# A change to a kernel

A Trainium2 kernel in raw Bass. Each change is traced through the code before it is run; then its result is given, and at the end why.

## The inputs

The reference program's inputs, by name, type and shape:

~~~text
x: float32 [16, 256, 256]
ctx_1024: float32 [16, 256, 256]
L0_xattn_gamma_media: float32 [256]
L0_xattn_beta_media: float32 [256]
L0_xattn_gamma_lat: float32 [256]
L0_xattn_beta_lat: float32 [256]
L0_xattn_Wq: float32 [256, 1024]
L0_xattn_bq: float32 [1024]
L0_xattn_Wkv: float32 [256, 2048]
L0_xattn_bkv: float32 [2048]
L0_xattn_Wo: float32 [1024, 256]
L0_xattn_bo: float32 [256]
L0_ffn_W1: float32 [1024, 256]
L0_ffn_b1: float32 [1024]
L0_ffn_W2: float32 [256, 1024]
L0_ffn_b2: float32 [256]
L0_ffn_scale: float32 []
L1_xattn_Wq_w: float32 [256, 256]
L1_xattn_Wq_b: float32 [256]
L1_xattn_Wk_w: float32 [256, 256]
L1_xattn_Wk_b: float32 [256]
L1_xattn_Wv_w: float32 [256, 256]
L1_xattn_Wv_b: float32 [256]
L1_ffn_Wg: float32 [8, 256, 256]
L1_ffn_Wu: float32 [8, 256, 256]
L1_ffn_Wd: float32 [8, 256, 256]
L1_ffn_Wr: float32 [256, 8]
L1_ffn_temperature: float32 [1]
~~~

## The kernel

This version passes the check below. Parts that the changes do not touch are left out, as marked.

~~~python
import concourse.bass as bass
from concourse import mybir
from contextlib import ExitStack
F32 = mybir.dt.float32
F32R = mybir.dt.float32r
ACT = mybir.ActivationFunctionType
ALU = mybir.AluOpType
AX = mybir.AxisListType
P = 128
B = 16
S = 256
D = 256
ST = S // P
DC = D // P
EPS = 1e-5
def f32(ap):
    return ap.bitcast(F32)
class Order:
    def __init__(self, names, first, before=None, step=0, turn=None):
        self.names, self.first, self.before = names, first, before
        self.step, self.turn = step, turn
# ... lines 22 to 25 left out
    def done(self, name, i):
        if name in self.names[:i]:
            return self.at(len(self.names[:i]) - 1 - self.names[:i][::-1].index(name)) + 1
        back = self.before.index_from_end(name)
        return self.at(-back) + 1
    def index_from_end(self, name):
        return self.names[::-1].index(name) + 1
def latent_attention(nc, x, ctx_in, x1, g_media, b_media, g_lat, b_lat, Wq, bq, Wkv, bkv, Wo, bo):
    H = 8
    DH = Wq.shape[1] // H
    INNER = H * DH
    KT = 2 * ST
    SK = KT * P
    QSCALE = float(DH) ** -0.5
    RING = 4
    HALF = INNER // 2
    def slot(h, prev, nxt):
        out = []
        if h + 2 < H or nxt:
            out.append(("K", (h + 2) % H))
        if h > 0 or prev:
            out.append(("O", (h - 1) % H))
        if h % 2 == 0 and (h + 2 < H or nxt):
            out.append(("Q", (h // 2 + 1) % (H // 2)))
        if h < KT:
            out.append(("V", KT + h))
        if h >= H - 2 and nxt:
            out += [("V", 2 * (h - H + 2)), ("V", 2 * (h - H + 2) + 1)]
        return out + [("T", h, 0), ("T", h, 1)]
# ... lines 55 to 68 left out
        def sb(name, shape, dt=F32):
            return ctx.enter_context(nc.sbuf_tensor("a_" + name, shape, dt))
        def pb(name, shape):
            return ctx.enter_context(nc.psum_tensor("a_" + name, shape, F32))
        def sem(name):
            return ctx.enter_context(nc.semaphore("a_" + name))
# ... lines 75 to 82 left out
        bq_raw, bq_s = sb("bq_raw", [P, H]), sb("bq_s", [P, H])
# ... lines 84 to 92 left out
        veps, rstd = sb("veps", [P, 3, ST]), sb("rstd", [P, 3, ST])
# ... lines 94 to 98 left out
        pr = sb("pr", [P, 2, ST, SK])
        pth, ptl = sb("pth", [P, KT, S], F32R), sb("ptl", [P, KT, S], F32R)
        oth, otl = sb("oth", [P, H, S], F32R), sb("otl", [P, H, S], F32R)
        nmax, rsum, rinv = sb("nmax", [P, 2, ST]), sb("rsum", [P, 2, ST]), sb("rinv", [P, 2, ST])
# ... lines 103 to 110 left out
        ring_full, ring_hi, ring_lo = sem("ring_full"), sem("ring_hi"), sem("ring_lo")
        in_x, in_c, in_res = sem("in_x"), sem("in_c"), sem("in_res")
        dve_step, pool_step, took = sem("dve_step"), sem("pool_step"), sem("took")
        var_ready, rstd_ready = sem("var_ready"), sem("rstd_ready")
        ln_ready, lnT_ready, aff_ready, kv_ready = sem("ln_ready"), sem("lnT_ready"), sem("aff_ready"), sem("kv_ready")
# ... lines 116 to 160 left out
            def take(s, value):
                pool.wait_ge(s, value)
                pool.sem_inc(took, 1)
# ... lines 164 to 269 left out
            def take(s, value):
                dve.wait_ge(s, value)
                dve.sem_inc(took, 1)
            def norm_stats(b, k):
                src = (c_in, x_in, x_ln)[k]
                if k == 2:
                    dve.wait_ge(ln_ready, b * 3 + 2)
                else:
                    dve.wait_ge((in_c, in_x)[k], b * 16 + 16)
                for t in range(ST):
                    last = nc.vector.bn_stats(stats[:, k, t, :], src[:, t, :])
                last.then_inc(dve_step, 1)
                take(dve_step, b * 3 + k + 1)
                for t in range(ST):
                    last = nc.vector.bn_aggr(mv[:, k, t, :], stats[:, k, t, :])
                last.then_inc(var_ready, 1)
            def norm_apply(b, k):
                src, dst = ((c_in, c_ln), (x_in, x_ln), (x_ln, x_ln2))[k]
                dve.wait_ge(rstd_ready, b * 3 + k + 1)
                for t in range(ST):
                    last = nc.vector.tensor_scalar(dst[:, t, :], src[:, t, :], mv[:, k, t, 0:1],
                                                   rstd[:, k, t:t + 1], ALU.subtract, ALU.mult)
                last.then_inc(ln_ready, 1)
# ... lines 293 to 498 left out
def ffn_attention_experts(nc, x1, ctxT, out, lora, W1T, b1, W2T, b2, scale, WqT, bq, WkT, bk, WvT, bv, Wg, Wu, Wd, Wr, temp):
    HID = W1T.shape[1]
    HC = HID // P
    E = Wg.shape[0]
    NL = 4
    A4 = D // NL
    GOLDEN_CENTER = 1.0 / 2.718281828459045
    GOLDEN_LOWER = 0.5 - 0.2876820724517809
# ... lines 507 to 525 stand in the diff
    ONLY_DVE = ("Y", "O")
    class Fills(Order):
        def __init__(self, names, first, hi_first, before, step=0, hi_step=0, turn=None):
# ... lines 529 to 539 left out
    with ctx:
        def sb(name, shape, dt=F32):
            return ctx.enter_context(nc.sbuf_tensor("b_" + name, shape, dt))
        def pb(name, shape):
            return ctx.enter_context(nc.psum_tensor("b_" + name, shape, F32))
        def sem(name):
            return ctx.enter_context(nc.semaphore("b_" + name))
        w1h, w1l = sb("w1h", [P, DC, HID], F32R), sb("w1l", [P, DC, HID], F32R)
        w2h, w2l = sb("w2h", [P, HC, D], F32R), sb("w2l", [P, HC, D], F32R)
# ... lines 549 to 558 stand in the diff
        mhalf = sb("mhalf", [P, ST])
        index = sb("index", [P, E])
# ... lines 561 to 567 stand in the diff
        hh, hl = sb("hh", [P, HC, S], F32R), sb("hl", [P, HC, S], F32R)
# ... lines 569 to 589 stand in the diff
        ring_full, ring_hi, ring_lo = sem("ring_full"), sem("ring_hi"), sem("ring_lo")
        x1_in, x1_biased, x2_ready, x2_biased, x3_ready = (
            sem(n) for n in ("x1_in", "x1_biased", "x2_ready", "x2_biased", "x3_ready"))
        ct_in, ct_hi, ct_lo = sem("ct_in"), sem("ct_hi"), sem("ct_lo")
        stats_ready, var_ready, rstd_ready, ln_ready = (
            sem(n) for n in ("stats_ready", "var_ready", "rstd_ready", "ln_ready"))
        odd_ready = sem("odd_ready")
        gel_ready, max_ready = sem("gel_ready"), sem("max_ready")
        gate_full, up_full, silu_done, he_ready, he_hi, he_lo, down_full, acc_ready = (
            sem(n) for n in ("gate_full", "up_full", "silu_done", "he_ready", "he_hi", "he_lo", "down_full", "acc_ready"))
        dist_ready, exps_ready, wts_ready = sem("dist_ready"), sem("exps_ready"), sem("wts_ready")
        route_step = sem("route_step")
        pool_step, took = sem("pool_step"), sem("took")
        out_done = sem("out_done")
# ... lines 604 to 612 left out
        def ln_no(t, which):
            if isinstance(t, int) and t == B - 1:
# ... lines 615 to 624 stand in the diff
        block = ctx.enter_context(nc.Block())
        @block.sync
        def _(sp):
# ... lines 628 to 645 stand in the diff
                        sp.dma_start(even[:], lora[n, 0:2 * NL:2, :].unsqueeze(0).to_broadcast([P, NL, D]))\
                            .then_inc(even_in, 16)
                    if k == CHUNKS // 2:
# ... lines 649 to 654 stand in the diff
            for dst, src in ((b2_b, b2), (bv_b, bv)):
                sp.dma_start(dst[:], src.to_broadcast([P, D])).then_inc(small_in, 16)
# ... lines 657 to 687 stand in the diff
                pool.wait_ge(s, value)
                pool.sem_inc(took, 1)
            nc.gpsimd.memset(ident[:], 0.0).then_inc(pool_step, 1)
            nc.gpsimd.memset(mhalf[:], -0.5).then_inc(pool_step, 1)
# ... lines 692 to 698 left out
            def rstd_of(n, base):
                take(var_ready, n + 1)
                nc.gpsimd.tensor_scalar(veps[:], mv[:, :, 1], EPS, 1.0, ALU.add, ALU.mult).then_inc(pool_step, 1)
                pool.wait_ge(pool_step, base + 1)
                nc.gpsimd.tensor_tensor(rstd[:], veps[:], mhalf[:], ALU.pow).then_inc(rstd_ready, 1)
            def bias_x1(n, l):
# ... lines 705 to 738 stand in the diff
                    rstd_of(ln_no(t, "A"), base + 1)
                    bias_x1(t + 1, ln_no(t, "A"))
# ... lines 741 to 766 stand in the diff
            def silu(i, e):
                act.wait_ge(gate_full, i * E + e + 1)
                nc.scalar.activation(act_e[:, e % 2, :], ps_g[:], ACT.Silu).then_inc(silu_done, 1)
            def hidden_high(i, e):
# ... lines 771 to 777 stand in the diff
                    return
                bank = ring[fills.bank(i, RING)]
# ... lines 780 to 788 left out
                if kind == "H":
# ... lines 790 to 797 left out
                    nc.scalar.activation(hh[:, 2 * n:2 * n + 2, :].rearrange("p c s -> p (c s)"), gel[n % 2],
                                         ACT.Copy).then_inc(ring_hi, 1)
                elif kind in "QK":
                    at, bias = (Q, bq_s) if kind == "Q" else (K, bk_s)
                    for k in range(DC):
# ... lines 803 to 811 stand in the diff
                act.wait_ge(dist_ready, t + 1)
                nc.scalar.activation(wz[:], dist[:], ACT.Exp, scale=-1.0 / 0.1).then_inc(exps_ready, 1)
                nc.scalar.activation(fb[:], dist[:], ACT.Exp, scale=-1.0 / 0.3).then_inc(exps_ready, 1)
# ... lines 815 to 852 stand in the diff
                take(stats_ready, n + 1)
# ... lines 854 to 859 stand in the diff
                                                   ALU.subtract, ALU.mult)
# ... lines 861 to 884 stand in the diff
            def hidden(i, e):
                dve.wait_ge(silu_done, i * E + e + 1)
                dve.wait_ge(up_full, i * E + e + 1)
                nc.vector.tensor_tensor(act_e[:, e % 2, :], act_e[:, e % 2, :], ps_u[:], ALU.mult).then_inc(he_ready, 1)
            def hidden_low(i, e):
                dve.wait_ge(he_hi, i * E + e + 1)
                nc.vector.tensor_tensor(hel[:, e % 2].rearrange("p c s -> p (c s)"), act_e[:, e % 2, :],
                                        f32(heh[:, e % 2]).rearrange("p c s -> p (c s)"), ALU.subtract)\
                    .then_inc(he_lo, 1)
            def weigh(i, e):
# ... lines 895 to 903 stand in the diff
                                                          ALU.mult, ALU.add)
                last.then_inc(acc_ready, 1)
            def low(fills, i, t, experts=False):
                name = fills.names[i]
                kind = name[0]
                bank = ring[fills.bank(i, RING)]
                cd = bank[:].rearrange("p (c d) -> p c d", c=2)
                if kind == "Y":
# ... lines 912 to 918 stand in the diff
                    return
                if kind == "O":
                    dve.wait_ge(ring_full, fills.at(i) + 1)
# ... lines 922 to 941 left out
                elif kind in "QK":
                    at, bias = (Q, bq_s) if kind == "Q" else (K, bk_s)
                    for k in range(DC):
                        last = nc.vector.scalar_tensor_tensor(hl[:, at + k, :], cd[:, k, :], bias[:, k:k + 1],
# ... lines 946 to 952 stand in the diff
                    dve.wait_ge(route_step, t * (ROUTE + 1) + 1)
# ... lines 954 to 956 left out
                else:
                    dh, dl = {"A": (xth[:], xtl[:]), "B": (xth[:], xtl[:]), "C": (xch[:], xcl[:]),
                              "V": (hh[:, V:V + 2, :], hl[:, V:V + 2, :]),
                              "T": (hh[:, PT:PT + 2, :], hl[:, PT:PT + 2, :])}[kind]
                    if kind == "A":
                        nc.vector.tensor_scalar(odd[:], cd[:, :, 2:2 + 4 * NL:2], lscale[:, 0:1], None, ALU.mult)\
# ... lines 963 to 1063 stand in the diff
            def product(out, parts, left_h, left_l, right_h, right_l):
                for n, part in enumerate(parts):
# ... lines 1066 to 1070 left out
            def fill(fills, i, t):
# ... lines 1072 to 1077 left out
                if kind in "ABC":
                    pe.wait_ge(ln_ready, (0 if fills is start else ln_no(t, kind)) + 1)
                    for c in range(DC):
                        for k in range(ST):
# ... lines 1082 to 1088 stand in the diff
                        last = product(cd[:, k, :], range(DC), lambda c: w1h[:, c, cols], lambda c: w1l[:, c, cols],
# ... lines 1090 to 1095 stand in the diff
                                       lambda c: w2h[:, c, :], lambda c: w2l[:, c, :])
                elif kind in "QK":
                    w, (rh, rl) = (0, (xth, xtl)) if kind == "Q" else (1, (cth, ctl))
                    if kind == "Q":
# ... lines 1100 to 1105 stand in the diff
                                       lambda c: rh[:, c, :], lambda c: rl[:, c, :])
                elif kind == "V":
# ... lines 1108 to 1135 left out
            def gate_up(i, e, first=False):
                for w, (ps, full) in enumerate(((ps_g, gate_full), (ps_u, up_full))):
                    if not first:
                        pe.wait_ge(silu_done if w == 0 else he_ready, i * E + e)
                    for k in range(2):
                        cols = slice(k * P, (k + 1) * P)
                        last = product(ps[:, k * S:(k + 1) * S], range(DC), lambda c: weh[:, w, e, c, cols],
                                       lambda c: wel[:, w, e, c, cols], lambda c: xch[:, c, :], lambda c: xcl[:, c, :])
# ... lines 1144 to 1150 stand in the diff
                                   lambda c: hel[:, e % 2, c, q], lambda c: weh[:, 2, e, c, :],
# ... lines 1152 to 1156 left out
            def turn(fills, t, experts, nb, nn):
                i = 0
                for e in range(E):
                    if e + 1 < E and experts:
# ... lines 1161 to 1166 stand in the diff
                        fill(fills, i, t)
# ... lines 1168 to 1196 left out
        WqT=arr(L1_xattn_Wq_w).T, bq1=cols(L1_xattn_Wq_b), WkT=arr(L1_xattn_Wk_w).T, bk1=cols(L1_xattn_Wk_b),
        WvT=arr(L1_xattn_Wv_w).T, bv1=row(L1_xattn_Wv_b), Wg=arr(L1_ffn_Wg), Wu=arr(L1_ffn_Wu), Wd=arr(L1_ffn_Wd),
# ... lines 1199 to 1213 left out
~~~

## The check

Each version is built for the chip and then run in the instruction-level simulator with its race detector on. The run must end, and the outputs must be finite and agree with the reference within bounds. A version can fail by a data race, a semaphore race, a deadlock, NaN or inf, wrong values, a read of memory that it has not written, or a refusal by the build. The simulator fills memory that was never written with NaN and refuses most reads of bytes that still belong to an earlier tile.

## Change 1, to the kernel above

~~~diff
--- before.py
+++ after.py
@@ -507,19 +507,22 @@
     GOLDEN_UPPER = 0.5
     QSCALE = float(D) ** -0.5
     RING = 5
+    STAGES = 3
     def slot(e, nb, nn):
         if e == 0 and nb:
             return [("H", n) for n in range(HC // 2)], []
         if e == 1 and nb:
-            return [("Y",)], [("K",), ("V",)]
+            return [], [("Y",)]
         if e == 2 and nb:
-            return [("B",)], [("Q",)]
+            return [("K",), ("V",)], [("B",)]
         if e == 3 and nb:
-            return [("S",)], ([("A",)] if nn else []) + [("T",)]
+            return [("Q",)], [("S",)]
         if e == 4 and nb:
-            return [("O",)], []
+            return [("T",)] + ([("A",)] if nn else []), [("O",)]
+        if e == 5 and nb:
+            return [], [("C",)]
         if e == 6 and nb:
-            return [("C",)], [("R",)]
+            return [], [("R",)]
         return [], []
     def turn_fills(nb, nn):
         return [f for e in range(E) for part in slot(e, nb, nn) for f in part]
@@ -549,10 +552,9 @@
         wqkvh, wqkvl = sb("wqkvh", [P, 3, DC, D], F32R), sb("wqkvl", [P, 3, DC, D], F32R)
         weh, wel = sb("weh", [P, 3, E, DC, D], F32R), sb("wel", [P, 3, E, DC, D], F32R)
         wrh, wrl = sb("wrh", [P, DC, E], F32R), sb("wrl", [P, DC, E], F32R)
-        wr_raw = sb("wr_raw", [P, DC, E])
-        stage = sb("stage", [P, 2, 2 * D])
+        stage = sb("stage", [P, STAGES, 2 * D])
         even = sb("even", [P, NL, D])
-        b1_s, bq_raw, bq_s, bk_s = sb("b1_s", [P, HC]), sb("bq_raw", [P, DC]), sb("bq_s", [P, DC]), sb("bk_s", [P, DC])
+        b1_s, bq_s, bk_s = sb("b1_s", [P, HC]), sb("bq_s", [P, DC]), sb("bk_s", [P, DC])
         b2_b, bv_b = sb("b2_b", [P, D]), sb("bv_b", [P, D])
         lscale, tinv, thalf = sb("lscale", [P, 1]), sb("tinv", [P, 1]), sb("thalf", [P, 1])
         ident = sb("ident", [P, P])
@@ -561,7 +563,6 @@
         x1_s, x2_s, acc = sb("x1_s", [P, ST, D]), sb("x2_s", [P, ST, D]), sb("acc", [P, ST, D])
         ln = sb("ln", [P, ST, D])
         stats, mv = sb("stats", [P, ST, 6]), sb("mv", [P, ST, 2])
-        veps, rstd = sb("veps", [P, ST]), sb("rstd", [P, ST])
         xth, xtl = sb("xth", [P, DC, S], F32R), sb("xtl", [P, DC, S], F32R)
         xch, xcl = sb("xch", [P, DC, S], F32R), sb("xcl", [P, DC, S], F32R)
         odd = sb("odd", [P, DC, 2 * NL])
@@ -569,21 +570,23 @@
         ct_raw = sb("ct_raw", [P, DC, S])
         cth, ctl = sb("cth", [P, DC, S], F32R), sb("ctl", [P, DC, S], F32R)
         pr = sb("pr", [P, ST, S])
-        lora_t = pr
         gel = [sb("gel", [P, ST * S])[:], pr[:].rearrange("p t s -> p (t s)")]
-        nmax, rsum, rinv = sb("nmax", [P, ST]), sb("rsum", [P, ST]), sb("rinv", [P, ST])
+        rows = sb("rows", [P, 9, ST])
+        veps, rstd, nmax, rsum, rinv, wsum, fsum, none_in, some_in = (rows[:, n, :] for n in range(9))
         act_e = sb("act_e", [P, 2, 2 * S])
         heh, hel = sb("heh", [P, 2, 2, S], F32R), sb("hel", [P, 2, 2, S], F32R)
-        th, sig, dist, near, wz, fb = (sb(n, [P, ST, E]) for n in ("th", "sig", "dist", "near", "wz", "fb"))
+        sig, dist, near, wz, fb = (sb(n, [P, ST, E]) for n in ("sig", "dist", "near", "wz", "fb"))
         top, mask, wts = (sb(n, [P, ST, E]) for n in ("top", "mask", "wts"))
         top_at = sb("top_at", [P, ST, E], mybir.dt.uint32)
         top_f = sb("top_f", [P, ST, 2])
-        wsum, fsum, none_in, some_in = (sb(n, [P, ST]) for n in ("wsum", "fsum", "none_in", "some_in"))
+        wr_raw, bq_raw = mask, none_in
         Q, K, V, PT = 0, 2, 4, 6
         ring = [pb(f"ring{i}", [P, 512]) for i in range(RING)]
         ps_g, ps_u, ps_d = pb("ps_g", [P, 512]), pb("ps_u", [P, 512]), pb("ps_d", [P, 512])
         small_in = sem("small_in")
-        stage_in = [sem(f"stage_in{j}") for j in range(2)]
+        stage_in = [sem(f"stage_in{j}") for j in range(STAGES)]
+        warm_in = [sem(f"warm_in{j}") for j in range(3)]
+        warm_hi, warm_lo = sem("warm_hi"), sem("warm_lo")
         stage_hi, stage_lo, stage_sum = sem("stage_hi"), sem("stage_lo"), sem("stage_sum")
         even_in, even_used, lora_out = sem("even_in"), sem("even_used"), sem("lora_out")
         consts, w_ready = sem("consts"), sem("w_ready")
@@ -615,10 +618,22 @@
                 return 1 + 3 * t + {"B": 0, "C": 1}[which]
             return 1 + t * 3 + {"B": 0, "A": 1, "C": 2}[which]
         CHUNKS = 8
-        PIECES = {4: (0, 1, 2), 5: (3, 4, 5), 6: (6, 7)}
+        PIECES = {(6, 1): (0,), (6, 2): (1,), (7, 0): (2,), (7, 1): (3,)}
+        LATE = {(0, 1): (4,), (0, 2): (5, 6), (1, 1): (7,)}
+        EARLY_PIECES, LATE_PIECES = range(7), range(7, CHUNKS)
+        WARM_SLOT = 4
+        def warm_weight(k):
+            if k < 3:
+                return wqkvh[:, k], wqkvl[:, k]
+            return weh[:, k % 3, k // 3 - 1], wel[:, k % 3, k // 3 - 1]
+        def warm_buffer(k):
+            return (acc[:].rearrange("p t d -> p (t d)"), act_e[:, 0, :], act_e[:, 1, :])[k % 3]
+        def warm_pieces(e):
+            first = 3 + WARM_SLOT * e
+            return range(min(first, WARM), min(first + WARM_SLOT, WARM))
         WARM = 3 * (E + 1)
         def piece_in(n, k):
-            return ((WARM + k % 2) // 2 + n * (CHUNKS // 2) + k // 2 + 1) * 16
+            return (n * len(range(k % STAGES, CHUNKS, STAGES)) + k // STAGES + 1) * 16
         x1_t = x1.rearrange("b (t p) d -> b p t d", p=P)
         out_t = out.rearrange("b (t p) d -> b p t d", p=P)
         ct_t = ctxT.rearrange("b (c p) s -> b p c s", p=P)
@@ -628,18 +643,19 @@
             def take(s, value):
                 sp.wait_ge(s, value)
                 sp.sem_inc(took, 1)
-            def weights_of(n, first):
-                for k in range(CHUNKS):
-                    take(stage_lo, n * CHUNKS + WARM + k - 1)
+            def weights_of(n, first, pieces):
+                for k in pieces:
+                    if k >= STAGES or not first:
+                        take(stage_lo, n * CHUNKS + max(k - STAGES + 1, 0))
                     if k < CHUNKS // 2:
                         src = W1T[k // 2 * P:(k // 2 + 1) * P, k % 2 * 2 * D:(k % 2 + 1) * 2 * D]
-                        dst = stage[:, k % 2, :]
+                        dst = stage[:, k % STAGES, :]
                     else:
                         g = k - CHUNKS // 2
                         src = W2T[g * 2 * P:(g + 1) * 2 * P, :].rearrange("(c p) d -> p c d", p=P)
-                        dst = stage[:, k % 2, :].rearrange("p (c d) -> p c d", c=2)
-                    sp.dma_start(dst, src).then_inc(stage_in[k % 2], 16)
-                    if k == 0:
+                        dst = stage[:, k % STAGES, :].rearrange("p (c d) -> p c d", c=2)
+                    sp.dma_start(dst, src).then_inc(stage_in[k % STAGES], 16)
+                    if k == 1:
                         take(lora_out, n * 16 + 16)
                         if not first:
                             take(even_used, n * 2)
@@ -649,6 +665,8 @@
                         take(even_used, n * 2 + 1)
                         sp.dma_start(even[:], lora[n, 2 * NL:4 * NL:2, :].unsqueeze(0).to_broadcast([P, NL, D]))\
                             .then_inc(even_in, 16)
+                        sp.dma_start(ct_raw[:], ct_t[n]).then_inc(ct_in, 16)
+            sp.sem_inc(out_done, 16)
             sp.dma_start(x1_s[:], x1_t[0]).then_inc(x1_in, 16)
             for dst, src in ((b1_s, b1), (bq_raw, bq), (bk_s, bk)):
                 sp.dma_start(dst[:], src).then_inc(small_in, 16)
@@ -657,31 +675,23 @@
             sp.dma_start(lscale[:], scale.to_broadcast([P, 1])).then_inc(small_in, 16)
             sp.dma_start(tinv[:], temp.to_broadcast([P, 1])).then_inc(small_in, 16)
             sp.dma_start(wr_raw[:], Wr.rearrange("(c p) e -> p c e", p=P)).then_inc(small_in, 16)
-            sp.dma_start(ct_raw[:], ct_t[0]).then_inc(ct_in, 16)
-            for k in range(WARM):
-                if k >= 2:
-                    sp.wait_ge(stage_lo, k - 1)
-                src = (WqT, WkT, WvT)[k] if k < 3 else (Wg, Wu, Wd)[k % 3][k // 3 - 1]
-                sp.dma_start(stage[:, (k + 1) % 2, :].rearrange("p (c d) -> p c d", c=DC),
-                             src.rearrange("(c p) d -> p c d", p=P)).then_inc(stage_in[(k + 1) % 2], 16)
             sp.wait_ge(ln_ready, 1)
             sp.dma_start(lora[0], ln[1:1 + 4 * NL, 0, :]).then_inc(lora_out, 16)
-            weights_of(0, True)
+            weights_of(0, True, range(CHUNKS))
             def turn(fills, t, experts, nb, nn):
                 if experts and nb:
-                    take(ct_lo, t)
-                    sp.dma_start(ct_raw[:], ct_t[t]).then_inc(ct_in, 16)
+                    weights_of(t, False, LATE_PIECES)
                 if nn:
                     take(x2_ready, t + 1)
                     sp.dma_start(x1_s[:], x1_t[t + 1]).then_inc(x1_in, 16)
                     take(ln_ready, ln_no(t, "A") + 1)
                     sp.dma_start(lora[t + 1], ln[1:1 + 4 * NL, 0, :]).then_inc(lora_out, 16)
-                    weights_of(t + 1, False)
+                    weights_of(t + 1, False, EARLY_PIECES)
                 if experts:
-                    take(acc_ready, t * E)
+                    take(acc_ready, t * E + 1)
                     sp.dma_start(out_t[t - 1], acc[:]).then_inc(out_done, 16)
             sections_of(sp, turn)
-            sp.wait_ge(out_done, 16 * B)
+            sp.wait_ge(out_done, 16 * B + 16)
         @block.gpsimd
         def _(pool):
             def take(s, value):
@@ -705,34 +715,57 @@
                 pool.wait_ge(ln_ready, l + 1)
                 nc.gpsimd.tensor_tensor(x1_s[:], x1_s[:], b2_b[:].unsqueeze(1).to_broadcast([P, ST, D]), ALU.add)\
                     .then_inc(x1_biased, 1)
-            def low_rank_2(n, base):
-                for g in range(NL):
+            def low_rank_1(n, base):
+                take(even_in, n * 32 + 16)
+                take(odd_ready, n + 1)
+                for k in range(NL):
+                    for j in range(2):
+                        i = k % 2 * 2 + j
+                        last = nc.gpsimd.tensor_scalar(ct_raw[:, j, :], even[:, i, :], odd[:, k // 2, i:i + 1], 1.0,
+                                                       ALU.mult, ALU.mult)
+                    last.then_inc(pool_step, 1)
+                    pool.wait_ge(pool_step, base + k + 1)
+                    pool.wait_ge(stage_in[k % STAGES], piece_in(n, k))
+                    nc.gpsimd.tensor_tensor(stage[:, k % STAGES, :], stage[:, k % STAGES, :],
+                                            ct_raw[:].rearrange("p c d -> p (c d)"), ALU.add).then_inc(stage_sum, 1)
+                    take(stage_sum, n * 2 * NL + k + 1)
+                pool.sem_inc(even_used, 1)
+            def low_rank_2(n, base, groups):
+                for g in groups:
                     k = NL + g
-                    pool.wait_ge(stage_in[k % 2], piece_in(n, k))
                     if g == 0:
                         pool.wait_ge(even_in, n * 32 + 32)
                         pool.wait_ge(odd_ready, n + 1)
                     for c in range(DC):
                         last = nc.gpsimd.tensor_tensor(
-                            lora_t[:, c, :].rearrange("p (i a) -> p i a", i=NL),
+                            ln[:, c, :].rearrange("p (i a) -> p i a", i=NL),
                             even[:].rearrange("p i (a m) -> p i a m", m=4)[:, :, :, g],
                             odd[:, c, NL:].unsqueeze(2).to_broadcast([P, NL, A4]), ALU.mult)
                     last.then_inc(pool_step, 1)
                     pool.wait_ge(pool_step, base + g + 1)
-                    nc.gpsimd.tensor_tensor(stage[:, k % 2, :], stage[:, k % 2, :],
-                                            lora_t[:].rearrange("p c d -> p (c d)"), ALU.add).then_inc(stage_sum, 1)
+                    pool.wait_ge(stage_in[k % STAGES], piece_in(n, k))
+                    nc.gpsimd.tensor_tensor(stage[:, k % STAGES, :], stage[:, k % STAGES, :],
+                                            ln[:].rearrange("p c d -> p (c d)"), ALU.add).then_inc(stage_sum, 1)
                     pool.wait_ge(stage_sum, n * 2 * NL + NL + g + 1)
-                pool.sem_inc(even_used, 1)
+                if groups[-1] == NL - 1:
+                    pool.sem_inc(even_used, 1)
             rstd_of(0, 2)
             pool.wait_ge(small_in, 16 * 8)
             bias_x1(0, 0)
-            low_rank_2(0, 3)
-            START = 3 + NL
+            low_rank_1(0, 3)
+            pool.wait_ge(ring_full, 1)
+            pool.wait_ge(lora_out, 16)
+            low_rank_2(0, 3 + NL, range(NL))
+            START = 3 + 2 * NL
+            LATE_G = 2
             def turn(fills, t, experts, nb, nn):
-                base = START + t * (3 + NL)
+                base = START + t * (3 + 2 * NL) - (LATE_G if experts else 0)
+                if nb and experts:
+                    low_rank_2(t, base - (NL - LATE_G), range(NL - LATE_G, NL))
+                    base = base + LATE_G
                 if nb:
                     rstd_of(ln_no(t, "B"), base)
-                    take(ln_ready, ln_no(t, "B") + 1)
+                    pool.wait_ge(ln_ready, ln_no(t, "B") + 1)
                     nc.gpsimd.tensor_tensor(x2_s[:], x2_s[:], bv_b[:].unsqueeze(1).to_broadcast([P, ST, D]),
                                             ALU.add).then_inc(x2_biased, 1)
                 if nn:
@@ -741,26 +774,37 @@
                 if nb:
                     rstd_of(ln_no(t, "C"), base + (2 if nn else 1))
                 if nn:
-                    low_rank_2(t + 1, base + 3)
+                    take(ct_lo, t + 1)
+                    low_rank_1(t + 1, base + 3)
+                    pool.wait_ge(ring_full, fills.done(("C",), len(fills.names)))
+                    low_rank_2(t + 1, base + 3 + NL, range(NL - LATE_G))
             sections_of(pool, turn)
         @block.scalar
         def _(act):
+            def warm_load(k):
+                if k >= 3:
+                    act.wait_ge(warm_lo, k - 2)
+                src = (WqT, WkT, WvT)[k] if k < 3 else (Wg, Wu, Wd)[k % 3][k // 3 - 1]
+                act.dma_start(warm_buffer(k).rearrange("p (c d) -> p c d", c=DC),
+                              src.rearrange("(c p) d -> p c d", p=P)).then_inc(warm_in[k % 3], 16)
+            def warm_high(k):
+                act.wait_ge(warm_in[k % 3], (k // 3 + 1) * 16)
+                nc.scalar.activation(warm_weight(k)[0].rearrange("p c d -> p (c d)"), warm_buffer(k), ACT.Copy,
+                                     scale=QSCALE if k == 0 else 1.0).then_inc(warm_hi, 1)
+                if 2 <= k + 2 < WARM and k >= 1:
+                    warm_load(k + 2)
+            for k in range(3):
+                warm_load(k)
             act.wait_ge(small_in, 16 * 8)
             nc.scalar.activation(bq_s[:], bq_raw[:], ACT.Copy, scale=QSCALE).then_inc(stage_hi, 1)
             nc.scalar.activation(wrh[:], wr_raw[:], ACT.Copy).then_inc(stage_hi, 1)
-            HI0 = 2
-            for k in range(WARM):
-                act.wait_ge(stage_in[(k + 1) % 2], (k // 2 + 1) * 16)
-                dst = wqkvh[:, k] if k < 3 else weh[:, k % 3, k // 3 - 1]
-                nc.scalar.activation(dst.rearrange("p c d -> p (c d)"), stage[:, (k + 1) % 2, :], ACT.Copy,
-                                     scale=QSCALE if k == 0 else 1.0).then_inc(stage_hi, 1)
             def weights_high(n, k):
                 act.wait_ge(stage_sum, n * 2 * NL + k + 1)
                 if k < NL:
                     dst = w1h[:, k // 2, k % 2 * 2 * D:(k % 2 + 1) * 2 * D]
                 else:
                     dst = w2h[:, 2 * (k - NL):2 * (k - NL) + 2, :].rearrange("p c d -> p (c d)")
-                nc.scalar.activation(dst, stage[:, k % 2, :], ACT.Copy).then_inc(stage_hi, 1)
+                nc.scalar.activation(dst, stage[:, k % STAGES, :], ACT.Copy).then_inc(stage_hi, 1)
             def context_high(t):
                 act.wait_ge(ct_in, t * 16 + 16)
                 nc.scalar.activation(cth[:], ct_raw[:], ACT.Copy).then_inc(ct_hi, 1)
@@ -771,7 +815,7 @@
                 act.wait_ge(he_ready, i * E + e + 1)
                 nc.scalar.activation(heh[:, e % 2].rearrange("p c s -> p (c s)"), act_e[:, e % 2, :], ACT.Copy)\
                     .then_inc(he_hi, 1)
-            def high(fills, i, t):
+            def high(fills, i, t, experts=False):
                 name = fills.names[i]
                 kind = name[0]
                 if kind in ONLY_DVE:
@@ -803,9 +847,11 @@
                         last = nc.scalar.activation(hh[:, at + k, :], cd[:, k, :], ACT.Identity, bias=bias[:, k:k + 1])
                     last.then_inc(ring_hi, 1)
                 elif kind == "R":
-                    nc.scalar.activation(th[:].rearrange("p t e -> p (t e)"), bank[:, 0:ST * E], ACT.Tanh,
+                    nc.scalar.activation(sig[:].rearrange("p t e -> p (t e)"), bank[:, 0:ST * E], ACT.Tanh,
                                          scale=thalf[:, 0:1]).then_inc(ring_hi, 1)
                 else:
+                    if kind == "C" and experts:
+                        act.wait_ge(up_full, t * E)
                     dst = {"A": xth[:], "B": xth[:], "C": xch[:], "V": hh[:, V:V + 2, :], "T": hh[:, PT:PT + 2, :]}[kind]
                     nc.scalar.activation(dst, cd, ACT.Copy).then_inc(ring_hi, 1)
             def routing_exps(t):
@@ -815,38 +861,51 @@
             high(start, 0, 0)
             for k in range(CHUNKS):
                 weights_high(0, k)
+                if k < 3:
+                    warm_high(k)
             def turn(fills, t, experts, nb, nn):
                 i = 0
+                def highs(names):
+                    nonlocal i
+                    for _ in names:
+                        high(fills, i, t, experts)
+                        i += 1
+                def steps_of(e, part):
+                    for k in PIECES.get((e, part), ()) if nn else ():
+                        weights_high(t + 1, k)
+                    for k in LATE.get((e, part), ()) if nb and experts else ():
+                        weights_high(t, k)
                 for e in range(E):
+                    steps_of(e, 0)
                     if e + 1 < E and experts:
                         silu(t - 1, e + 1)
                     elif e + 1 == E and nb:
                         silu(t, 0)
-                    if e == 0 and nb:
+                    before, after = slot(e, nb, nn)
+                    if e == 0 and experts:
+                        routing_exps(t - 1)
+                        hidden_high(t - 1, 1)
+                    highs(before[:2])
+                    if not experts:
+                        for k in warm_pieces(e):
+                            warm_high(k)
+                    if e == 1 and nb:
                         context_high(t)
-                    before, after = slot(e, nb, nn)
-                    for _ in before:
-                        high(fills, i, t)
-                        i += 1
-                    if e + 1 < E and experts:
+                    if 0 < e < E - 1 and experts:
                         hidden_high(t - 1, e + 1)
                     elif e + 1 == E and nb:
                         hidden_high(t, 0)
-                    for _ in after:
-                        high(fills, i, t)
-                        i += 1
-                    if e == 6 and nb:
-                        routing_exps(t)
-                    if nn:
-                        for k in PIECES.get(e, ()):
-                            weights_high(t + 1, k)
+                    highs(before[2:])
+                    steps_of(e, 1)
+                    highs(after)
+                    steps_of(e, 2)
             sections_of(act, turn)
         @block.vector
         def _(dve):
             def take(s, value):
                 dve.wait_ge(s, value)
                 dve.sem_inc(took, 1)
-            def layer_norm(n, src):
+            def norm_stats(n, src):
                 for k in range(ST):
                     last = nc.vector.bn_stats(stats[:, k, :], src[:, k, :])
                 last.then_inc(stats_ready, 1)
@@ -854,6 +913,7 @@
                 for k in range(ST):
                     last = nc.vector.bn_aggr(mv[:, k, :], stats[:, k, :])
                 last.then_inc(var_ready, 1)
+            def norm_apply(n, src):
                 dve.wait_ge(rstd_ready, n + 1)
                 for k in range(ST):
                     last = nc.vector.tensor_scalar(ln[:, k, :], src[:, k, :], mv[:, k, 0:1], rstd[:, k:k + 1],
@@ -861,24 +921,19 @@
                 last.then_inc(ln_ready, 1)
             def weights_low(n, k):
                 if k < NL:
-                    dve.wait_ge(stage_in[k % 2], piece_in(n, k))
-                    if k == 0:
-                        dve.wait_ge(even_in, n * 32 + 16)
-                        dve.wait_ge(odd_ready, n + 1)
-                    for j in range(2):
-                        i = k % 2 * 2 + j
-                        part = stage[:, k % 2, j * D:(j + 1) * D]
-                        last = nc.vector.scalar_tensor_tensor(part, even[:, i, :], odd[:, k // 2, i:i + 1], part,
-                                                              ALU.mult, ALU.add)
-                    last.then_inc(stage_sum, 1)
-                    if k == NL - 1:
-                        dve.wait_ge(stage_sum, n * 2 * NL + NL)
-                        dve.sem_inc(even_used, 1)
                     dh, dl = (w[:, k // 2, k % 2 * 2 * D:(k % 2 + 1) * 2 * D] for w in (w1h, w1l))
                 else:
                     dh, dl = (w[:, 2 * (k - NL):2 * (k - NL) + 2, :].rearrange("p c d -> p (c d)") for w in (w2h, w2l))
-                dve.wait_ge(stage_hi, n * CHUNKS + 2 + WARM + k + 1)
-                nc.vector.tensor_tensor(dl, stage[:, k % 2, :], f32(dh), ALU.subtract).then_inc(stage_lo, 1)
+                dve.wait_ge(stage_hi, n * CHUNKS + 2 + k + 1)
+                nc.vector.tensor_tensor(dl, stage[:, k % STAGES, :], f32(dh), ALU.subtract).then_inc(stage_lo, 1)
+            def warm_low(k):
+                dve.wait_ge(warm_hi, k + 1)
+                dh, dl = (w.rearrange("p c d -> p (c d)") for w in warm_weight(k))
+                if k == 0:
+                    nc.vector.scalar_tensor_tensor(dl, warm_buffer(k), QSCALE, f32(dh), ALU.mult, ALU.subtract)\
+                        .then_inc(warm_lo, 1)
+                else:
+                    nc.vector.tensor_tensor(dl, warm_buffer(k), f32(dh), ALU.subtract).then_inc(warm_lo, 1)
             def context_low(t):
                 dve.wait_ge(ct_hi, t + 1)
                 nc.vector.tensor_tensor(ctl[:], ct_raw[:], f32(cth[:]), ALU.subtract).then_inc(ct_lo, 1)
@@ -895,9 +950,9 @@
                 dve.wait_ge(down_full, i * E + e + 1)
                 if e == 0:
                     dve.wait_ge(wts_ready, i + 1)
-                    dve.wait_ge(out_done, i * 16)
+                    dve.wait_ge(out_done, i * 16 + 16)
                 else:
-                    dve.wait_ge(acc_ready, i * E + e)
+                    dve.wait_ge(acc_ready, i * E + e + 1)
                 for k in range(ST):
                     last = nc.vector.scalar_tensor_tensor(acc[:, k, :], ps_d[:, k * D:(k + 1) * D],
                                                           wts[:, k, e:e + 1], (x2_s if e == 0 else acc)[:, k, :],
@@ -912,7 +967,7 @@
                     dve.wait_ge(ring_full, fills.at(i) + 1)
                     dve.wait_ge(x1_biased, t + 1)
                     if experts:
-                        dve.wait_ge(acc_ready, (t - 1) * E + 1)
+                        dve.wait_ge(acc_ready, (t - 1) * E + 2)
                     nc.vector.tensor_tensor(x2_s[:], cd, x1_s[:], ALU.add).then_inc(x2_ready, 1)
                     dve.wait_ge(x2_ready, t + 1)
                     dve.sem_inc(ring_lo, 1)
@@ -946,7 +1001,7 @@
                                                               f32(hh[:, at + k, :]), ALU.add, ALU.subtract)
                     last.then_inc(ring_lo, 1)
                 elif kind == "R":
-                    nc.vector.tensor_scalar(sig[:], th[:], 0.5, 0.5, ALU.mult, ALU.add).then_inc(ring_lo, 1)
+                    nc.vector.tensor_scalar(sig[:], sig[:], 0.5, 0.5, ALU.mult, ALU.add).then_inc(ring_lo, 1)
                     dve.wait_ge(ring_lo, fills.at(i) + 1)
                     nc.vector.tensor_scalar(dist[:], sig[:], GOLDEN_CENTER, None, ALU.subtract)
                     nc.vector.tensor_scalar(near[:], sig[:], GOLDEN_LOWER, None, ALU.is_ge).then_inc(route_step, 1)
@@ -963,101 +1018,118 @@
                             .then_inc(odd_ready, 1)
                     nc.vector.tensor_tensor(dl, cd, f32(dh), ALU.subtract).then_inc(ring_lo, 1)
             ROUTE = 14
-            def routing(t):
-                n = [0]
-                def stage_of(*run):
-                    for ins in run:
-                        last = ins()
-                    last.then_inc(route_step, 1)
-                    n[0] += 1
-                    take(route_step, t * (ROUTE + 1) + 1 + n[0])
+            def routing(i, part):
                 v = nc.vector
+                tiles = range(ST)
                 def wide(a):
                     return a[:].unsqueeze(2).to_broadcast([P, ST, E])
-                take(exps_ready, t * 2 + 2)
-                tiles = range(ST)
-                stage_of(lambda: v.tensor_tensor(wz[:], wz[:], near[:], ALU.mult),
-                         *[lambda k=k: v.max(top[:, k, :], fb[:, k, :]) for k in tiles])
-                stage_of(lambda: v.reduce_sum(wsum[:], wz[:], AX.X),
-                         *[lambda k=k: v.max_index(top_at[:, k, :], top[:, k, :], fb[:, k, :]) for k in tiles])
-                stage_of(lambda: v.tensor_scalar(none_in[:], wsum[:], 1e-8, None, ALU.is_lt),
-                         lambda: v.tensor_copy(top_f[:], top_at[:, :, 0:2]))
-                stage_of(lambda: v.tensor_scalar(some_in[:], none_in[:], -1.0, 1.0, ALU.mult, ALU.add),
-                         *[lambda k=k: v.tensor_scalar(mask[:, k, :], index[:], top_f[:, k, 0:1], None, ALU.is_equal)
-                           for k in tiles])
-                stage_of(*[lambda k=k: v.scalar_tensor_tensor(mask[:, k, :], index[:], top_f[:, k, 1:2],
-                                                              mask[:, k, :], ALU.is_equal, ALU.add) for k in tiles])
-                stage_of(lambda: v.tensor_tensor(fb[:], fb[:], mask[:], ALU.mult),
-                         lambda: v.tensor_tensor(wz[:], wz[:], wide(some_in), ALU.mult))
-                stage_of(lambda: v.reduce_sum(fsum[:], fb[:], AX.X))
-                stage_of(lambda: v.tensor_scalar(fsum[:], fsum[:], 1e-8, None, ALU.max))
-                stage_of(lambda: v.reciprocal(fsum[:], fsum[:]))
-                stage_of(lambda: v.tensor_tensor(fsum[:], fsum[:], none_in[:], ALU.mult))
-                stage_of(*[lambda k=k: v.scalar_tensor_tensor(wz[:, k, :], fb[:, k, :], fsum[:, k:k + 1], wz[:, k, :],
-                                                              ALU.mult, ALU.add) for k in tiles])
-                stage_of(lambda: v.reduce_sum(wsum[:], wz[:], AX.X))
-                stage_of(lambda: v.tensor_scalar(wsum[:], wsum[:], 1e-8, None, ALU.max))
-                stage_of(lambda: v.reciprocal(wsum[:], wsum[:]))
-                assert n[0] == ROUTE
-                v.tensor_tensor(wts[:], wz[:], wide(wsum), ALU.mult).then_inc(wts_ready, 1)
+                stages = [
+                    [lambda: v.tensor_tensor(wz[:], wz[:], near[:], ALU.mult)] +
+                    [lambda k=k: v.max(top[:, k, :], fb[:, k, :]) for k in tiles],
+                    [lambda: v.reduce_sum(wsum[:], wz[:], AX.X)] +
+                    [lambda k=k: v.max_index(top_at[:, k, :], top[:, k, :], fb[:, k, :]) for k in tiles],
+                    [lambda: v.tensor_scalar(none_in[:], wsum[:], 1e-8, None, ALU.is_lt),
+                     lambda: v.tensor_copy(top_f[:], top_at[:, :, 0:2])],
+                    [lambda: v.tensor_scalar(some_in[:], none_in[:], -1.0, 1.0, ALU.mult, ALU.add)] +
+                    [lambda k=k: v.tensor_scalar(mask[:, k, :], index[:], top_f[:, k, 0:1], None, ALU.is_equal)
+                     for k in tiles],
+                    [lambda k=k: v.scalar_tensor_tensor(mask[:, k, :], index[:], top_f[:, k, 1:2],
+                                                        mask[:, k, :], ALU.is_equal, ALU.add) for k in tiles],
+                    [lambda: v.tensor_tensor(fb[:], fb[:], mask[:], ALU.mult),
+                     lambda: v.tensor_tensor(wz[:], wz[:], wide(some_in), ALU.mult)],
+                    [lambda: v.reduce_sum(fsum[:], fb[:], AX.X)],
+                    [lambda: v.tensor_scalar(fsum[:], fsum[:], 1e-8, None, ALU.max)],
+                    [lambda: v.reciprocal(fsum[:], fsum[:])],
+                    [lambda: v.tensor_tensor(fsum[:], fsum[:], none_in[:], ALU.mult)],
+                    [lambda k=k: v.scalar_tensor_tensor(wz[:, k, :], fb[:, k, :], fsum[:, k:k + 1], wz[:, k, :],
+                                                        ALU.mult, ALU.add) for k in tiles],
+                    [lambda: v.reduce_sum(wsum[:], wz[:], AX.X)],
+                    [lambda: v.tensor_scalar(wsum[:], wsum[:], 1e-8, None, ALU.max)],
+                    [lambda: v.reciprocal(wsum[:], wsum[:])]]
+                assert len(stages) == ROUTE
+                if part == 0:
+                    take(exps_ready, i * 2 + 2)
+                first, last = ((0, 5), (5, 10), (10, ROUTE))[part]
+                for n in range(first, last):
+                    if n > 0:
+                        take(route_step, i * (ROUTE + 1) + 1 + n)
+                    for run in stages[n]:
+                        ins = run()
+                    ins.then_inc(route_step, 1)
+                if last == ROUTE:
+                    take(route_step, i * (ROUTE + 1) + 1 + ROUTE)
+                    v.tensor_tensor(wts[:], wz[:], wide(wsum), ALU.mult).then_inc(wts_ready, 1)
+            dve.sem_inc(acc_ready, 1)
             dve.wait_ge(x1_in, 16)
-            layer_norm(0, x1_s)
+            norm_stats(0, x1_s)
+            norm_apply(0, x1_s)
             dve.wait_ge(small_in, 16 * 8)
             nc.vector.reciprocal(tinv[:], tinv[:]).then_inc(w_ready, 1)
             dve.wait_ge(w_ready, 1)
             nc.vector.tensor_scalar(thalf[:], tinv[:], 0.5, None, ALU.mult).then_inc(w_ready, 1)
             dve.wait_ge(stage_hi, 2)
             nc.vector.tensor_tensor(wrl[:], wr_raw[:], f32(wrh[:]), ALU.subtract).then_inc(w_ready, 1)
-            for k in range(WARM):
-                dve.wait_ge(stage_hi, 2 + k + 1)
-                dh, dl = (wqkvh[:, k], wqkvl[:, k]) if k < 3 else (weh[:, k % 3, k // 3 - 1], wel[:, k % 3, k // 3 - 1])
-                dh, dl = f32(dh).rearrange("p c d -> p (c d)"), dl.rearrange("p c d -> p (c d)")
-                if k == 0:
-                    nc.vector.scalar_tensor_tensor(dl, stage[:, 1, :], QSCALE, dh, ALU.mult, ALU.subtract)\
-                        .then_inc(stage_lo, 1)
-                else:
-                    nc.vector.tensor_tensor(dl, stage[:, (k + 1) % 2, :], dh, ALU.subtract).then_inc(stage_lo, 1)
             low(start, 0, 0)
             for k in range(CHUNKS):
                 weights_low(0, k)
+                if k < 3:
+                    warm_low(k)
             def turn(fills, t, experts, nb, nn):
                 i = 0
+                def lows(names):
+                    nonlocal i
+                    for _ in names:
+                        low(fills, i, t, experts)
+                        i += 1
+                def steps_of(e, part):
+                    for k in PIECES.get((e, part), ()) if nn else ():
+                        weights_low(t + 1, k)
+                    for k in LATE.get((e, part), ()) if nb and experts else ():
+                        weights_low(t, k)
                 for e in range(E):
-                    if e == 0 and nb:
-                        context_low(t)
+                    before, after = slot(e, nb, nn)
+                    steps_of(e, 0)
+                    if e == 5 and nb:
+                        if nn:
+                            dve.wait_ge(lora_out, t * 16 + 32)
+                        norm_apply(ln_no(t, "C"), x2_s)
                     if e + 1 < E and experts:
                         hidden(t - 1, e + 1)
                     elif e + 1 == E and nb:
                         hidden(t, 0)
-                    before, after = slot(e, nb, nn)
-                    for f in before:
-                        low(fills, i, t, experts)
-                        i += 1
-                        if f[0] == "Y" and not experts:
-                            dve.wait_ge(lora_out, 16)
-                        if f[0] == "Y":
-                            layer_norm(ln_no(t, "B"), x2_s)
-                        if f[0] == "O" and nn:
-                            dve.wait_ge(lora_out, t * 16 + 32)
-                        if f[0] == "O":
-                            layer_norm(ln_no(t, "C"), x2_s)
-                    if e + 1 < E and experts:
+                    if e == 2 and nb:
+                        norm_apply(ln_no(t, "B"), x2_s)
+                    if e == 0 and experts:
+                        routing(t - 1, 0)
+                        hidden_low(t - 1, 1)
+                        routing(t - 1, 1)
+                    lows(before[:2])
+                    if not experts:
+                        for k in warm_pieces(e):
+                            warm_low(k)
+                    if e == 1 and nb:
+                        context_low(t)
+                    if e == 0 and experts:
+                        routing(t - 1, 2)
+                    if 0 < e < E - 1 and experts:
                         hidden_low(t - 1, e + 1)
                     elif e + 1 == E and nb:
                         hidden_low(t, 0)
+                    steps_of(e, 1)
+                    if e == 3 and nn:
+                        dve.wait_ge(x1_in, t * 16 + 32)
+                        norm_stats(ln_no(t, "A"), x1_s)
                     if experts:
                         weigh(t - 1, e)
-                    for _ in after:
-                        low(fills, i, t, experts)
-                        i += 1
-                    if e == 2 and nn:
-                        dve.wait_ge(x1_in, t * 16 + 32)
-                        layer_norm(ln_no(t, "A"), x1_s)
-                    if nn:
-                        for k in PIECES.get(e, ()):
-                            weights_low(t + 1, k)
-                    if e == E - 1 and nb:
-                        routing(t)
+                    lows(before[2:])
+                    lows(after)
+                    if e == 3 and nn:
+                        norm_apply(ln_no(t, "A"), x1_s)
+                    if e == 1 and nb:
+                        norm_stats(ln_no(t, "B"), x2_s)
+                    if e == 4 and nb:
+                        norm_stats(ln_no(t, "C"), x2_s)
+                    steps_of(e, 2)
             sections_of(dve, turn)
         @block.tensor
         def _(pe):
@@ -1082,7 +1154,7 @@
                             last = nc.tensor.transpose(cd[:, c, k * P:(k + 1) * P], ln[:, k, c * P:(c + 1) * P], ident[:])
                 elif kind == "H":
                     if name[1] == 0:
-                        pe.wait_ge(stage_lo, t * CHUNKS + WARM + CHUNKS)
+                        pe.wait_ge(stage_lo, t * CHUNKS + NL)
                         pe.wait_ge(ring_lo, fills.done(("A",), i))
                     for k in range(2):
                         cols = slice((2 * name[1] + k) * P, (2 * name[1] + k + 1) * P)
@@ -1090,6 +1162,7 @@
                                        lambda c: xth[:, c, :], lambda c: xtl[:, c, :])
                 elif kind == "Y":
                     pe.wait_ge(ring_lo, fills.done(("H", HC // 2 - 1), i))
+                    pe.wait_ge(stage_lo, t * CHUNKS + CHUNKS)
                     for k in range(ST):
                         q = slice(k * P, (k + 1) * P)
                         last = product(cd[:, k, :], range(HC), lambda c: hh[:, c, q], lambda c: hl[:, c, q],
@@ -1100,6 +1173,8 @@
                         pe.wait_ge(ring_lo, fills.done(("B",), i))
                     else:
                         pe.wait_ge(ct_lo, t + 1)
+                        if fills.turn is None and t == 0:
+                            pe.wait_ge(warm_lo, 3)
                     for k in range(DC):
                         cols = slice(k * P, (k + 1) * P)
                         last = product(cd[:, k, :], range(DC), lambda c: wqkvh[:, w, c, cols], lambda c: wqkvl[:, w, c, cols],
@@ -1144,7 +1219,7 @@
                     last.then_inc(full, 1)
             def down(i, e):
                 pe.wait_ge(he_lo, i * E + e + 1)
-                pe.wait_ge(acc_ready, i * E + e)
+                pe.wait_ge(acc_ready, i * E + e + 1)
                 for k in range(ST):
                     q = slice(k * P, (k + 1) * P)
                     last = product(ps_d[:, k * D:(k + 1) * D], range(2), lambda c: heh[:, e % 2, c, q],
@@ -1161,6 +1236,8 @@
                         gate_up(t - 1, e + 1)
                     elif e + 1 == E and nb:
                         pe.wait_ge(ring_lo, fills.done(("C",), i))
+                        if not experts:
+                            pe.wait_ge(warm_lo, WARM)
                         gate_up(t, 0, first=not experts)
                     before, after = slot(e, nb, nn)
                     for _ in before:
~~~

### Trace

1. Hunks in order.
- `slot` is rescheduled: Y at e=1, K/V and B at e=2, Q/S at e=3, T/A/O at e=4, C at e=5, R at e=6. `STAGES = 3`.
- `stage` gains a third slice. `wr_raw`/`bq_raw` alias `mask`/`none_in`. Small rows move into `rows`. `th` merges into `sig`, and `lora_t` goes.
- New semaphores are `warm_in` (3), `warm_hi`, `warm_lo` and a third `stage_in`. `PIECES`/`LATE`, `piece_in` and the warm helpers change.
- SP: split `weights_of`, `ct_raw` load inside it, `out_done` seeded by 16.
- Pool: `low_rank_1` (scratch `ct_raw`), `low_rank_2` (scratch `ln`), new `pool_step` bases.
- ACT: warm loads, reordered steps, `up_full` wait before C.
- DVE: split norms, `warm_low`, routing in parts, `acc_ready` seeded by 1.
- PE: `stage_lo`, `warm_lo` and `acc_ready` waits.

2. Space, in KiB per partition: w1 16, w2 16, wqkv 12, we 96, stage 6, even 4, b2/bv 2, ident 0.5, x1/x2/acc 6, ln 2, xt/xc 8, ct three 6, pr and gel 4, hh/hl 16, act_e 4, heh/hel 8. The sum is 206.5, or 211456 bytes. The small tensors total near 1.0 KiB, about 1250 bytes if each is rounded to 32. The Trainium skill gives about 208 KiB usable after the descriptor scratch, 212992 bytes. The sum is about 212700 at worst: it fits narrowly. PSUM stays at 5+3 banks.

3. Stage ring. Slice 0 holds pieces 0,3,6, slice 1 holds 1,4,7, slice 2 holds 2,5. `piece_in` counts 3, 3 and 2 per item, which matches. Loading piece 3 of item n waits `stage_lo` n*8+1 (piece 0 consumed); piece 7 waits n*8+5 (piece 4 consumed). Pieces 0..2 wait n*8, the whole preceding item. `stage_hi` is 2 plus 8 per item, as `weights_low` expects.

4. `pool_step`. Two memsets, rstd to 3, `low_rank_1` to 7, `low_rank_2` to 11 = START. Turn 0: B 12, A 13, C 14, `low_rank_1` 18, two groups 20. Turn 1: base = 11+11-2 = 20; the late call takes 18 and g=2 waits 21, correct; base 22 then serves B. That turn ends at 31, and turn 2's base is 11+22-2 = 31. The counts hold.

5. Can SP, pool, ACT and DVE wait in a ring over the late pieces? In turn t pool takes g=2 with piece 6 already loaded, then waits for piece 7. SP needs `stage_lo` t*8+5, from `weights_low(t, 4)` at (0,1). That needs `weights_high(t,4)`, whose `stage_sum` t*8+5 was given in the turn before. ACT runs `highs(before[2:])` ahead of this step while DVE runs it ahead of its `lows(before[2:])`. ACT's H2/H3 reuse `gel[0]`/`gel[1]` from H0/H1, whose lows DVE has passed; the exact gel waits are left out, but no printed line makes them depend on H2's low. Piece 7 is consumed at (1,1), before DVE's Y, and PE's Y waits t*8+8. No cycle is found.

6. Early pieces for t+1: `low_rank_1` needs odd (A low, e=4), even and `ct_lo` t+1 (e=1). DVE takes piece 0 at (6,1), 1 at (6,2), 2 at (7,0), 3 at (7,1); piece 6 waits n*8+4, which (7,1) supplies. ACT uses the same order.

7. `ct_raw` as scratch. Pool writes after `ct_lo` t+1, so both context readers are finished. SP reloads it after `even_used` n*2+1, raised behind the last `stage_sum` wait. `context_high` waits `ct_in`. Ordered, and the initial write precedes every read.

8. `ln` has several writers. Pool's startup scratch waits `ring_full` 1 and `lora_out` 16. DVE's `norm_apply` B waits `rstd_ready`, issued by pool after the scratch's `stage_sum` wait. A follows the DVE low of B, hence PE's transposes. C waits `lora_out` t*16+32 and follows the low of A. Pool's next scratch waits `ring_full` for C. Each handover has its wait.

9. C moved ahead of `gate_up(t - 1, 7)`, which reads `xch`. Is the old operand overwritten? ACT waits `act.wait_ge(up_full, t * E)`, so all eight gate/up pairs of t-1 are complete; DVE's `xcl` follows through `ring_hi`. Can that wait stall? `gate_up` 7 needs silu 6 and hidden 6, both issued earlier in e=5 by ACT and DVE; `down` 5 needs `he_lo` 6 and `acc_ready` after weigh 4, from e=4. It is reachable.

10. Warm weights. `warm_pieces` covers 3..26 over e=0..5. Loading k waits `warm_lo` k-2, meaning piece k-3 was read by DVE, itself after ACT's `warm_hi`. Piece 8's load follows `warm_high(6)` and waits for 6, already reachable in DVE's matching order. The buffers `acc` and both halves of `act_e` are free: PE waits `warm_lo` 27 before `gate_up(0,0)`, so silu cannot overwrite early; `acc` is next written in turn 1. K's wait for 3 depends on `fills.turn is None`, whose setting is left out; even without it, Y's wait on the H3 low follows DVE's `warm_low(2)`. QSCALE appears in both halves of piece 0.

11. Seeds. `acc_ready` starts at 1: weigh e waits i*E+e+1, down the same, Y (t-1)*E+2 after weigh 0, SP t*E+1 after weigh 7. `out_done` starts at 16; weigh waits i*16+16 and the tail 16B+16. The first output DMA comes after the first of these waits through `acc_ready`, so different increments cannot meet one wait. The Trainium skill advises a DMA semaphore be zero at first use; a sequencer increment well before that DMA is a blemish whose effect the printed lines do not show as wrong.

12. Routing in parts: `near` gives 1, then 14 stages, 15 per item. Stage n waits i*15+1+n, so every dependent pair has its wait across the parts. Item t-1 is finished in e=0, before `weigh` and long before R of t rewrites `dist` and `near`. ACT's `sig` rewrite follows DVE's reads through `dist_ready`. ACT gives `exps_ready` before it waits on `hidden_high(t-1,1)`, and DVE's hidden precedes part 0.

13. `heh[1]` at e=0: could ACT overwrite it before `down(t-2,7)` reads? Its `silu` waited for `gate_up(t-1,1)`, which follows that down; the Trainium skill says matmuls complete in program order. Safe.

14. Aliases: `wr_raw` and `mask` are both [P,2,8]; `bq_raw` and `none_in` [P,2]. Their raw readers are done by `stage_hi` 2 and DVE's own `wrl`, long before routing writes. mv, stats and rstd: A's stats follow B's apply, C's follow A's, with pool reads ordered by `rstd_ready`.

15. No fault was established. The riskiest new access is C's write of `xch` a slot early, closed by `act.wait_ge(up_full, t * E)`; the narrow space sum and unseen gel waits are the residue. The forecast is a pass.

Verdict before the run: it passes the check (chance of passing: 80 in 100).

### Result

The version passed the check.

## Why change 1 passed

A near version was refused by the build:

~~~text
ValueError: I-3830: Engine Pool is invalid for TensorScalarPtr instruction. Must be DVE. A scalar_tensor_tensor runs only on the Vector engine (DVE), and the compiler refuses the program. Use nc.vector.scalar_tensor_tensor
  line 1250, in program: ffn_attention_experts(nc, x1, ctxT, out, lora, *b_args)
  line 697, in ffn_attention_experts: @block.gpsimd
  line 755, in _: low_rank_1(0)
  line 728, in low_rank_1: last = nc.gpsimd.scalar_tensor_tensor(part, even[:, i, :], odd[:, k // 2, i:i + 1], part,
~~~

From that version to this one (the hunks that bear on the fault; 8 others are left out):

~~~diff
--- before.py
+++ after.py
@@ -666,4 +666,5 @@
                         sp.dma_start(even[:], lora[n, 2 * NL:4 * NL:2, :].unsqueeze(0).to_broadcast([P, NL, D]))\
                             .then_inc(even_in, 16)
+                        sp.dma_start(ct_raw[:], ct_t[n]).then_inc(ct_in, 16)
             sp.sem_inc(out_done, 16)
             sp.dma_start(x1_s[:], x1_t[0]).then_inc(x1_in, 16)
@@ -675,5 +676,4 @@
             sp.dma_start(tinv[:], temp.to_broadcast([P, 1])).then_inc(small_in, 16)
             sp.dma_start(wr_raw[:], Wr.rearrange("(c p) e -> p c e", p=P)).then_inc(small_in, 16)
-            sp.dma_start(ct_raw[:], ct_t[0]).then_inc(ct_in, 16)
             sp.wait_ge(ln_ready, 1)
             sp.dma_start(lora[0], ln[1:1 + 4 * NL, 0, :]).then_inc(lora_out, 16)
@@ -683,6 +683,4 @@
                     weights_of(t, False, LATE_PIECES)
                 if nn:
-                    take(ct_lo, t + 1)
-                    sp.dma_start(ct_raw[:], ct_t[t + 1]).then_inc(ct_in, 16)
                     take(x2_ready, t + 1)
                     sp.dma_start(x1_s[:], x1_t[t + 1]).then_inc(x1_in, 16)
@@ -718,16 +716,18 @@
                 nc.gpsimd.tensor_tensor(x1_s[:], x1_s[:], b2_b[:].unsqueeze(1).to_broadcast([P, ST, D]), ALU.add)\
                     .then_inc(x1_biased, 1)
-            def low_rank_1(n):
+            def low_rank_1(n, base):
                 take(even_in, n * 32 + 16)
                 take(odd_ready, n + 1)
                 for k in range(NL):
-                    take(stage_in[k % STAGES], piece_in(n, k))
                     for j in range(2):
                         i = k % 2 * 2 + j
-                        part = stage[:, k % STAGES, j * D:(j + 1) * D]
-                        last = nc.gpsimd.scalar_tensor_tensor(part, even[:, i, :], odd[:, k // 2, i:i + 1], part,
-                                                              ALU.mult, ALU.add)
-                    last.then_inc(stage_sum, 1)
-                pool.wait_ge(stage_sum, n * 2 * NL + NL)
+                        last = nc.gpsimd.tensor_scalar(ct_raw[:, j, :], even[:, i, :], odd[:, k // 2, i:i + 1], 1.0,
+                                                       ALU.mult, ALU.mult)
+                    last.then_inc(pool_step, 1)
+                    pool.wait_ge(pool_step, base + k + 1)
+                    pool.wait_ge(stage_in[k % STAGES], piece_in(n, k))
+                    nc.gpsimd.tensor_tensor(stage[:, k % STAGES, :], stage[:, k % STAGES, :],
+                                            ct_raw[:].rearrange("p c d -> p (c d)"), ALU.add).then_inc(stage_sum, 1)
+                    take(stage_sum, n * 2 * NL + k + 1)
                 pool.sem_inc(even_used, 1)
             def low_rank_2(n, base, groups):
@@ -753,12 +753,12 @@
             pool.wait_ge(small_in, 16 * 8)
             bias_x1(0, 0)
-            low_rank_1(0)
+            low_rank_1(0, 3)
             pool.wait_ge(ring_full, 1)
             pool.wait_ge(lora_out, 16)
-            low_rank_2(0, 3, range(NL))
-            START = 3 + NL
+            low_rank_2(0, 3 + NL, range(NL))
+            START = 3 + 2 * NL
             LATE_G = 2
             def turn(fills, t, experts, nb, nn):
-                base = START + t * (3 + NL) - (LATE_G if experts else 0)
+                base = START + t * (3 + 2 * NL) - (LATE_G if experts else 0)
                 if nb and experts:
                     low_rank_2(t, base - (NL - LATE_G), range(NL - LATE_G, NL))
@@ -775,7 +775,8 @@
                     rstd_of(ln_no(t, "C"), base + (2 if nn else 1))
                 if nn:
-                    low_rank_1(t + 1)
+                    take(ct_lo, t + 1)
+                    low_rank_1(t + 1, base + 3)
                     pool.wait_ge(ring_full, fills.done(("C",), len(fills.names)))
-                    low_rank_2(t + 1, base + 3, range(NL - LATE_G))
+                    low_rank_2(t + 1, base + 3 + NL, range(NL - LATE_G))
             sections_of(pool, turn)
         @block.scalar
~~~

The easiest place to break was the move of the low-rank update of W1 from DVE to Pool. The near version wrote `nc.gpsimd.scalar_tensor_tensor(part, even[:, i, :], odd[:, k // 2, i:i + 1], part,`, and the message gives the rule: "A scalar_tensor_tensor runs only on the Vector engine (DVE)". Before change 1, DVE issued that fused form through `nc.vector`, which kept it legal.

The passing version splits the update. `nc.gpsimd.tensor_scalar(ct_raw[:, j, :], even[:, i, :], odd[:, k // 2, i:i + 1], 1.0,` forms the product, and `nc.gpsimd.tensor_tensor` adds it into `stage`. Neither is the refused instruction, and both operate on SBUF.

The split needs scratch and order. `pool.wait_ge(pool_step, base + k + 1)` completes the product before the add, and `take(stage_sum, n * 2 * NL + k + 1)` completes the add before the next product. In the loop, `take(ct_lo, t + 1)` keeps the scratch off the context until both halves are made. The reload of `ct_raw` in `weights_of` follows `take(even_used, n * 2 + 1)`. The extra four `pool_step` increments per item are carried by `3 + 2 * NL`: turn 1 starts at 20, turn 2 at 31. How the near version would have run without the refusal: not run.

The trace in hindsight. The forecast was right. Steps 4 and 7 cover what the split needs: the `pool_step` bases, recounted as 11, 20, 22 and 31, and the ownership of `ct_raw`. What is missing is a legality check of the new Pool instructions: no step asks whether `tensor_scalar` with a per-partition scalar is allowed on Pool. The near version fell on a question of that kind, over `scalar_tensor_tensor`. Step 2's 211456 bytes recounts, and the build accepted the total. Steps 5, 10, 12 and 13 rest partly on left-out lines: the gel waits, the setting of `fills.turn`, the `dist_ready` increment and the place of `down` in PE's turn. The pass settles these for the simulator. Step 11's seeded `out_done` passed there too; the chip was not run.

To carry over. When work moves from DVE to Pool, check each instruction against the engines that accept it. If a fused operation is split, follow the scratch buffer's earlier readers, its reload and the step counts that the extra instruction shifts.
